# A change to a kernel

A Trainium2 kernel in Tile for eight cores. Each change is traced through the code before it is run; then its result is given, and at the end why.

## The inputs

From the reference program:

~~~python
kernel_name = 'mk_adj_ffn_d1_adj_r2_2548f5'
_drawn_inputs = setup_float32
def setup_float32(seed: int=0):
    np.random.seed(seed)
    _w = jnp.asarray
    def _rec_inputs():
        import jax
        import jax.numpy as jnp
        _gk = jax.random.key(0)
        x = -0.0002928 + 1 * jax.random.normal(jax.random.fold_in(_gk, 1), (8192, 128), jnp.float32)
        _w = (1.0 + jnp.arange(8192, dtype=jnp.float32)) ** (-0.5)
        _w = _w / _w.mean()
        _pij = jnp.clip(0.000488281 * _w[:, None] * _w[None, :], 0.0, 1.0)
        _a = jax.random.uniform(jax.random.fold_in(_gk, 2), (8192, 8192)) < _pij
        _a = jnp.logical_or(_a, jnp.eye(8192, dtype=bool))
        _af = _a.astype(jnp.float32)
        _af = _af * jax.random.uniform(jax.random.fold_in(_gk, 3), (8192, 8192), jnp.float32, 0.05, 6.10351e-05)
        adj = _af
        return (x, adj)
    x, adj = _rec_inputs()
    def _L0_gnn_setup():
        import jax, jax.numpy as jnp
        import numpy as np
        N_NODES = 8192
        D_FEAT = 128
        key = jax.random.key(0)
        k1, k2, k3, k4 = jax.random.split(key, 4)
        X = jax.random.normal(k1, (N_NODES, D_FEAT), dtype=jnp.float32)
        A_hat = jax.random.uniform(k2, (N_NODES, N_NODES), dtype=jnp.float32) / N_NODES
        w = jax.random.uniform(k3, (N_NODES,), dtype=jnp.float32)
        W_agg = jax.random.normal(k4, (D_FEAT, D_FEAT), dtype=jnp.float32) / np.sqrt(D_FEAT)
        return {'X': X, 'A_hat': A_hat, 'w': w, 'W_agg': W_agg}
    _L0_gnn_all = _L0_gnn_setup()
    _L0_gnn_in = {k: v for k, v in _L0_gnn_all.items() if k in ('w', 'W_agg')}
    del _L0_gnn_all
    def _L0_ffn_setup():
        import jax, jax.numpy as jnp
        import numpy as np
        C = 128
        HID = 512
        E = 8
        TEMP = 1.0
        key = jax.random.key(0)
        ks = jax.random.split(key, 7)
        x = jax.random.normal(ks[0], (8, 8192, C), dtype=jnp.float32)
        W1 = jax.random.normal(ks[1], (C, HID), dtype=jnp.float32) * 0.02
        b1 = jnp.zeros((HID,), dtype=jnp.float32)
        Wg = jax.random.normal(ks[2], (HID, E), dtype=jnp.float32) * 0.02
        bg = jnp.zeros((E,), dtype=jnp.float32)
        Wd = jax.random.normal(ks[3], (E, HID, C), dtype=jnp.float32) * 0.02
        bd = jnp.zeros((E, C), dtype=jnp.float32)
        return {'x': x, 'W1': W1, 'b1': b1, 'Wg': Wg, 'bg': bg, 'Wd': Wd, 'bd': bd}
    _L0_ffn_all = _L0_ffn_setup()
    _L0_ffn_in = {k: v for k, v in _L0_ffn_all.items() if k in ('W1', 'b1', 'Wg', 'bg', 'Wd', 'bd')}
    del _L0_ffn_all
    return {'x': x, 'adj': adj, 'L0_gnn_w': _L0_gnn_in['w'], 'L0_gnn_W_agg': _L0_gnn_in['W_agg'], 'L0_ffn_W1': _L0_ffn_in['W1'], 'L0_ffn_b1': _L0_ffn_in['b1'], 'L0_ffn_Wg': _L0_ffn_in['Wg'], 'L0_ffn_bg': _L0_ffn_in['bg'], 'L0_ffn_Wd': _L0_ffn_in['Wd'], 'L0_ffn_bd': _L0_ffn_in['bd']}
def setup_float32(seed=0):
    import zlib
    import numpy as np
    out = dict(_drawn_inputs(seed))
    spreads = {'L0_ffn_b1': (0.0, 0.8), 'L0_ffn_bg': (0.0, 0.594), 'L0_ffn_bd': (0.0, 0.8)}
    factors = {'L0_ffn_W1': 6.929, 'L0_ffn_Wg': 6.729, 'L0_ffn_Wd': 8.0}
    for name, (base, spread) in spreads.items():
        noise = np.random.default_rng([zlib.crc32(name.encode()), seed]).standard_normal(out[name].shape)
        drawn = base * np.exp(spread * noise) if base else spread * noise
        out[name] = jnp.asarray(drawn.astype(out[name].dtype))
    for name, factor in factors.items():
        out[name] = (out[name] * factor).astype(out[name].dtype)
    return out
def setup_inputs():
    return {k: jnp.asarray(v).astype(jnp.bfloat16) for k, v in setup_float32(0).items()}
~~~

## The kernel

This version passes the check below. Parts that the changes do not touch are left out, as marked.

~~~python
import numpy as np
import concourse.bass as bass
import concourse.tile as tile
from concourse import mybir
from concourse.libnrt import (
    PhysicalAddress,
    get_dma_mask_from_physical,
    logical_to_physical_core_id,
)
F32 = mybir.dt.float32
BF16 = mybir.dt.bfloat16
F16 = mybir.dt.float16
I32 = mybir.dt.int32
U32 = mybir.dt.uint32
ACTF = mybir.ActivationFunctionType
ALU = mybir.AluOpType
AX = mybir.AxisListType
N = 8192
D = 128
HID = 512
E = 8
ROWS = N // 8
NT = ROWS // 128
# ... lines 24 to 31 stand in the diff
        "L0_gnn_w": (("core_a", "core_b", "hbm"),),
    }
def kernel(tc, ins, outs):
    nc = tc.nc
    x, adj = ins["x"], ins["adj"]
    out = outs[0]
    ET = mybir.EngineType
    ident_dram = nc.inline_tensor(np.eye(128, dtype=np.float32), name="ident_c")
    iota_dram = nc.inline_tensor(
        np.tile(np.arange(8, dtype=np.float32), (128, 1)), name="iota_c"
    )
    from contextlib import ExitStack
# ... lines 44 to 53 stand in the diff
        ps_m = ep(tc.psum_pool(name="ps_m", bufs=2))
        ep(tc.manual_schedule(engines={ET.PE, ET.Activation, ET.DVE, ET.SP, ET.Pool}))
        pid_a = nc.scalar.partition_id()
        pid_s = nc.sync.partition_id()
        pid_g = nc.gpsimd.partition_id()
        xq = x.rearrange("(q r) d -> q r d", q=4)
        xo = const.tile([128, NS, D], BF16, name="xo")
        for q in range(4):
            eng, pid = ((nc.scalar, pid_a), (nc.sync, pid_s))[q % 2]
            eng.dma_start(
                out=xo[32 * q : 32 * q + 32].rearrange("p (c e) d -> p c (e d)", e=2),
                in_=xq[q, bass.ds(pid * (32 * NS) + 32 * LOC, 32 * NS), :].rearrange(
                    "(c j e) d -> j c (e d)", j=32, e=2
                ),
            )
        ident = const.tile([128, 128], F32, name="ident")
        nc.scalar.dma_start(out=ident[:], in_=ident_dram[:])
        xs = const.tile([128, 64, D], BF16, name="xs")
        def load_xs(t0, n):
            for q in range(4):
                nc.sync.dma_start(
                    out=xs[32 * q : 32 * q + 32, t0 : t0 + n, :].rearrange(
                        "p (c e) d -> p c (e d)", e=2
                    ),
                    in_=xq[q, 32 * t0 : 32 * (t0 + n), :].rearrange(
                        "(c j e) d -> j c (e d)", j=32, e=2
                    ),
                )
        a_tiles = []
        def load_a(ci, f0):
            t0, nt, F = CHUNKS[ci]
            a = apool.tile([128, 4096], BF16, name="a")
            for q in range(4):
                nc.sync.dma_start(
                    out=a[32 * q : 32 * q + 32, 0 : nt * 4 * F].rearrange(
                        "p (g f) -> p g f", f=F
                    ),
                    in_=adj[
                        t0 * 128 : (t0 + nt) * 128,
                        q * 2048 + f0 : q * 2048 + f0 + F,
                    ].rearrange("(i g) f -> i g f", i=32),
                )
            a_tiles.append(a)
        PIECES = [
            (ci, f0) for ci in range(len(CHUNKS)) for f0 in range(0, 2048, CHUNKS[ci][2])
        ]
        xr = const.tile([128, NT, D], BF16, name="xr")
        gw = const.tile([128, NT], BF16, name="gw")
        wagg = const.tile([128, D], BF16, name="wagg")
        w1 = const.tile([128, HID], BF16, name="w1")
        b1 = const.tile([128, 4], BF16, name="b1")
        wg = const.tile([128, 4, E], BF16, name="wg")
        bg = const.tile([128, E], BF16, name="bg")
        bd = const.tile([E, D], BF16, name="bd")
# ... lines 108 to 119 stand in the diff
        nc.vector.memset(warm[:], 0.0)
        one = const.tile([128, 1], F32, name="one")
        nc.vector.memset(one[:], 1.0)
        nc.scalar.activation(one[:], one[:], ACTF.Sqrt)
        pool_loads = [
            (xr[:, t0 : t0 + nt, :].rearrange("p t d -> p (t d)"),
             x[bass.ds(pid_g * ROWS + t0 * 128, nt * 128), :].rearrange(
                 "(p t) d -> p (t d)", t=nt))
            for t0, nt, _ in CHUNKS
        ] + [
            (gw[:, t0 : t0 + nt],
             ins["L0_gnn_w"][t0 * 128 : (t0 + nt) * 128].rearrange("(p t) -> p t", t=nt))
            for t0, nt, _ in CHUNKS
        ]
        for o_, i_ in pool_loads:
            nc.gpsimd.dma_start(out=o_, in_=i_)
        def load_weights():
            nc.gpsimd.dma_start(out=wagg[:], in_=ins["L0_gnn_W_agg"][:, :])
            nc.gpsimd.dma_start(out=w1[:], in_=ins["L0_ffn_W1"][:, :])
            nc.gpsimd.dma_start(
                out=b1[:], in_=ins["L0_ffn_b1"][:].rearrange("(p h) -> p h", h=4)
            )
            nc.gpsimd.dma_start(
                out=wg[:], in_=ins["L0_ffn_Wg"][:, :].rearrange("(p h) e -> p h e", h=4)
            )
            nc.gpsimd.dma_start(
                out=bg[:], in_=ins["L0_ffn_bg"][:].unsqueeze(0).broadcast_to([128, E])
            )
            nc.gpsimd.dma_start(out=bd[:], in_=ins["L0_ffn_bd"][:, :])
            nc.gpsimd.dma_start(out=iota8[:], in_=iota_dram[:])
        def rstd(dst, var, n):
# ... lines 151 to 167 stand in the diff
        mv_o = const.tile([128, NS, 2], F32, name="mv_o")
        bs_l = const.tile([128, LOC, 6], F32, name="bs_l")
        mv_l = const.tile([128, LOC, 2], F32, name="mv_l")
        def bn(src, bs, lo, hi):
            for t in range(lo, hi):
                nc.vector.bn_stats(bs[:, t, :], src[:, t, :])
        def aggr(bs, mv, lo, hi):
            for t in range(lo, hi):
                nc.vector.bn_aggr(mv[:, t, :], bs[:, t, :])
        def root(mv, st, lo, hi):
            nc.vector.tensor_scalar(st[:, lo:hi], mv[:, lo:hi, 1], EPS, None, ALU.add)
            nc.scalar.activation(st[:, lo:hi], st[:, lo:hi], ACTF.Sqrt)
        def finish(mv, st, n, lo, hi):
            nc.vector.reciprocal(st[:, lo:hi], st[:, lo:hi])
            nc.vector.scalar_tensor_tensor(
                st[:, n + lo : n + hi], mv[:, lo:hi, 0], -1.0, st[:, lo:hi],
                ALU.mult, ALU.mult,
            )
        bn(xo, bs_o, 0, NS)
        aggr(bs_o, mv_o, 0, NS)
        root(mv_o, st_own, 0, NS)
        bn(xs, bs_l, 0, 3)
        finish(mv_o, st_own, NS, 0, NS)
        pst = ps_m.tile([128, 128], F32, name="pst", tag="m")
        nc.tensor.transpose(pst[0 : 2 * NS, :], st_own[:], ident[:])
        st_snd = const.tile([2 * NS, 128], F32, name="st_snd")
        bn(xs, bs_l, 3, 6)
        nc.vector.tensor_copy(st_snd[:], pst[0 : 2 * NS, :])
# ... lines 196 to 226 stand in the diff
        xn = const.tile([128, 64, D], F16, name="xn")
        st_all = const.tile([128, 8, 2 * NS], F32, name="st_all")
        def normalise(t):
            if t < LOC:
                rr, nb = st_loc[:, t : t + 1], st_loc[:, LOC + t : LOC + t + 1]
            else:
                r, k = (t - LOC) // NS, (t - LOC) % NS
                rr, nb = st_all[:, r, k : k + 1], st_all[:, r, NS + k : NS + k + 1]
            if t % 2 == 0:
                nc.scalar.activation(
                    xn[:, t, :], xs[:, t, :], ACTF.Identity, bias=nb, scale=rr
                )
            else:
                nc.gpsimd.tensor_scalar(
                    xn[:, t, :], xs[:, t, :], rr, nb, ALU.mult, ALU.add
                )
        st_rcv = const.tile([2 * NS, 8, 128], F32, name="st_rcv")
        with tc.collective(replica_groups=GROUPS, shared_outs=[st_rcv[:]], sems=1) as cc:
            (rs,) = cc.sems
            inc = cc.remote_dma_broadcast_einops(
                st_rcv[:], st_snd[:], remote_sem=rs, repeat="R p f -> S p R f"
# ... lines 248 to 265 stand in the diff
        th = const.tile([128, NT], F32, name="th")
        sg = const.tile([128, NT], F32, name="sg")
        oms = const.tile([128, NT], F32, name="oms")
# ... lines 269 to 523 stand in the diff
            for arm in tc.SwitchCoreId([ET.Pool]):
                lg_ = arm.logical
                rank = lg_ % 8
                phys = [
                    logical_to_physical_core_id(
                        lg_ - rank + r, arm.node_id_4 & 1, trn_type="TRN2"
                    )
                    for r in range(8)
                ]
                masks = [get_dma_mask_from_physical(phys[r], phys[0]) for r in range(8)]
                total = sum(m.bit_count() for m in masks[1:])
                outv = out.rearrange("(r n) d -> r n d", r=8)
                def store(t0, nt, lo, hi, src):
                    nc.gpsimd.dma_start(
                        out=outv[lo:hi, t0 * 128 : (t0 + nt) * 128, :].rearrange(
                            "r (p t) d -> p r (t d)", t=nt
                        ),
                        in_=src.rearrange("p r t d -> p r (t d)"),
                    )
                if rank == 0:
                    cc.wait_entry_barrier(synchronizes=[land[:]])
                    for (s0, sn), ls in zip(SENDS, cc.sems):
                        mine = [c for c in CHUNKS if s0 <= c[0] < s0 + sn]
                        for t0, nt, _ in mine:
                            store(t0, nt, 0, 1, osb[:, t0 : t0 + nt, :].unsqueeze(1))
                        cc.wait_inc(ls, total, acquire=[land[:, :, s0 : s0 + sn, :]])
                        for t0, nt, _ in mine:
                            store(t0, nt, 1, 8, land[:, 1:8, t0 : t0 + nt, :])
                else:
                    pa0 = PhysicalAddress.from_phys(phys[0])
                    for (s0, sn), ls in zip(SENDS, cc.sems):
                        cc.remote_dma(
                            land[:, rank, s0 : s0 + sn, :],
                            osb[:, s0 : s0 + sn, :],
# ... lines 558 to 562 left out
~~~

## The check

Each version is built for the chip and then run in the instruction-level simulator with its race detector on. The run must end, and the outputs must be finite and agree with the reference within bounds. A version can fail by a data race, a semaphore race, a deadlock, NaN or inf, wrong values, a read of memory that it has not written, or a refusal by the build. The simulator fills memory that was never written with NaN and refuses most reads of bytes that still belong to an earlier tile. Tile gives a tile its slot at its first write; tiles of one tag take their slots in the order in which the code first writes them, while other ready work may be reordered; a deadlock over slots is found when the kernel is built. The race detector takes semaphore waits and drains, with what follows from them, as order. Queue order serves between TensorE's matmuls and transposes, except in the row-tile case below; on another engine it does not order a compute instruction's write after an earlier compute instruction's read, whatever the distance. It also counts as data races, when nothing orders them, two engines on one PSUM bank and 32-partition quadrant, reads included; two matmuls from different row tiles of one tiling mode into one bank and quadrant; and two Pool instructions in which different Q7 cores both read or both write the same 16 partitions, the cores being counted from each operand's start partition. A wait on an engine's compute instruction covers its earlier compute instructions. Most reads of SBUF or PSUM bytes last written under another tensor's name are refused, padding included.

## Change 1, to the kernel above

~~~diff
--- before.py
+++ after.py
@@ -24,8 +24,66 @@
 EPS = 1e-5
 GROUPS = [list(range(8))]
 LOC = 16
+MAXR = 256
+APOOL, ATPOOL = 6, 5
 NS = (64 - LOC) // 8
-CHUNKS = [(0, 3, 256), (3, 2, 512), (5, 2, 512), (7, 1, 512)]
+CHUNKS = [(0, 2, 512), (2, 2, 512), (4, 2, 512), (6, 1, 512), (7, 1, 512)]
+class Plan:
+    HOP = 0.17
+    def __init__(self, free, slots):
+        self.ops, self.free, self.slots = [], dict(free), dict(slots)
+    def add(self, eng, dur, prio, emit, deps=(), acq=(), rel=(), after=0.0, lat=0.0):
+        op = dict(eng=eng, dur=dur, prio=(prio, len(self.ops)), emit=emit, acq=acq,
+                  rel=rel, deps=[d for d in deps if d is not None], after=after, lat=lat,
+                  start=None)
+        self.ops.append(op)
+        return op
+    def run(self):
+        todo, slots, rels, free = list(self.ops), dict(self.slots), [], dict(self.free)
+        now, order = 0.0, []
+        while todo:
+            for t, p in [r for r in rels if r[0] <= now + 1e-9]:
+                slots[p] += 1
+            rels = [r for r in rels if r[0] > now + 1e-9]
+            nxt = [r[0] for r in rels]
+            busy = set()
+            for op in sorted(todo, key=lambda o: o["prio"]):
+                if op["eng"] in busy:
+                    continue
+                if any(d["start"] is None for d in op["deps"]):
+                    if op["eng"] == "SP":
+                        busy.add("SP")
+                    continue
+                ready = max(
+                    [op["after"], free[op["eng"]]]
+                    + [d["start"] + d["dur"] + d["lat"] + (self.HOP if d["eng"] != op["eng"] else 0.06)
+                       for d in op["deps"]]
+                )
+                if ready > now + 1e-9:
+                    nxt.append(ready)
+                    if op["eng"] == "SP":
+                        busy.add("SP")
+                    continue
+                if any(slots[p] <= 0 for p in op["acq"]):
+                    if op["eng"] == "SP":
+                        busy.add("SP")
+                    continue
+                for p in op["acq"]:
+                    slots[p] -= 1
+                op["start"] = now
+                free[op["eng"]] = now + op["dur"]
+                for p in op["rel"]:
+                    rels.append((now + op["dur"] + self.HOP, p))
+                    nxt.append(now + op["dur"] + self.HOP)
+                nxt.append(now + op["dur"])
+                busy.add(op["eng"])
+                order.append(op)
+                todo.remove(op)
+            if todo:
+                nxt = [t for t in nxt if t > now + 1e-9]
+                assert nxt, "the plan cannot run"
+                now = min(nxt)
+        return order
 def input_shard_spec():
     return {
         "adj": (("core_a", "core_b", "hbm"), None),
@@ -44,10 +102,11 @@
     with ExitStack() as es:
         ep = es.enter_context
         const = ep(tc.sbuf_pool(name="const", bufs=1))
-        apool = ep(tc.sbuf_pool(name="apool", bufs=6))
-        atpool = ep(tc.sbuf_pool(name="atpool", bufs=5))
+        apool = ep(tc.sbuf_pool(name="apool", bufs=APOOL))
+        atpool = ep(tc.sbuf_pool(name="atpool", bufs=ATPOOL))
         wk = ep(tc.sbuf_pool(name="wk", bufs=2))
         sm = ep(tc.sbuf_pool(name="sm", bufs=3))
+        zp = ep(tc.sbuf_pool(name="zp", bufs=3))
         ps_y = ep(tc.psum_pool(name="ps_y", bufs=2))
         ps_e = ep(tc.psum_pool(name="ps_e", bufs=2))
         ps_h = ep(tc.psum_pool(name="ps_h", bufs=2))
@@ -108,12 +167,6 @@
         wd = const.tile([128, E, 4, D], BF16, name="wd")
         iota8 = const.tile([128, 8], F32, name="iota8")
         load_xs(0, LOC)
-        load_a(*PIECES[0])
-        load_a(*PIECES[1])
-        load_xs(LOC, 16)
-        load_a(*PIECES[2])
-        load_a(*PIECES[3])
-        load_xs(LOC + 16, 48 - LOC)
         mhalf = const.tile([128, 8], F32, name="mhalf")
         nc.gpsimd.memset(mhalf[:], -0.5)
         warm = const.tile([128, 512], BF16, name="warm")
@@ -151,17 +204,6 @@
             ve = sm.tile([128, 8], F32, name="ve")
             nc.gpsimd.tensor_scalar(ve[:, 0:n], var, EPS, None, ALU.add)
             nc.gpsimd.tensor_tensor(dst, ve[:, 0:n], mhalf[:, 0:n], ALU.pow)
-        def stats8(src, st):
-            bs = sm.tile([128, 8, 6], F32, name="bs")
-            mv = sm.tile([128, 8, 2], F32, name="mv")
-            for t in range(8):
-                nc.vector.bn_stats(bs[:, t, :], src[:, t, :])
-            for t in range(8):
-                nc.vector.bn_aggr(mv[:, t, :], bs[:, t, :])
-            rstd(st[:, 0:8], mv[:, :, 1], 8)
-            nc.vector.scalar_tensor_tensor(
-                st[:, 8:16], mv[:, :, 0], -1.0, st[:, 0:8], ALU.mult, ALU.mult
-            )
         st_own = const.tile([128, 2 * NS], F32, name="st_own")
         st_loc = const.tile([128, 2 * LOC], F32, name="st_loc")
         bs_o = const.tile([128, NS, 6], F32, name="bs_o")
@@ -196,31 +238,24 @@
         bn(xs, bs_l, 6, 8)
         aggr(bs_l, mv_l, 0, 8)
         root(mv_l, st_loc, 0, 8)
-        bn(xs, bs_l, 8, 10)
         finish(mv_l, st_loc, LOC, 0, 8)
-        bn(xs, bs_l, 10, LOC)
-        aggr(bs_l, mv_l, 8, LOC)
-        root(mv_l, st_loc, 8, LOC)
         identb = const.tile([128, 128], F16, name="identb")
         at_tiles = {}
-        def transpose_a(i):
+        def transpose_a(i, part, parts):
             ci, f0 = PIECES[i]
             t0, nt, F = CHUNKS[ci]
-            a = a_tiles[i]
             n = nt * 4 * F
-            at = atpool.tile([128, 4096], BF16, name="at")
-            nc.vector.transpose(
-                at[:, 0:n].bitcast(I32).rearrange(
-                    "p (c b i) -> p b c i", c=F // 64, b=nt * 4
-                ),
-                a[:, 0:n].bitcast(I32).rearrange(
-                    "p (b c i) -> p b c i", b=nt * 4, c=F // 64
-                ),
-            )
-            at_tiles[i] = at
-        transpose_a(0)
-        finish(mv_l, st_loc, LOC, 8, LOC)
-        transpose_a(1)
+            if part == 0:
+                at_tiles[i] = atpool.tile([128, 4096], BF16, name="at")
+            c = F // 64 // parts
+            src = a_tiles[i][:, 0:n].bitcast(I32).rearrange(
+                "p (b c i) -> p b c i", b=nt * 4, c=F // 64
+            )
+            dst = at_tiles[i][:, 0:n].bitcast(I32).rearrange(
+                "p (c b i) -> p b c i", c=F // 64, b=nt * 4
+            )
+            cs = slice(part * c, part * c + c)
+            nc.vector.transpose(dst[:, :, cs, :], src[:, :, cs, :])
         pw = ps_y.tile([128, 512], F32, name="pw", tag="py")
         for i in range(12):
             nc.tensor.matmul(pw[:], warm[:, 0:128], warm[:], start=True, stop=True)
@@ -248,18 +283,7 @@
             )
             cc.wait_inc(rs, inc, acquire=[st_rcv[:]])
         load_weights()
-        for t in range(LOC):
-            normalise(t)
         nc.scalar.activation(identb[:], ident[:], ACTF.Copy)
-        def gathered():
-            pst2 = ps_m.tile([128, 8, 2 * NS], F32, name="pst2", tag="m")
-            for r in range(8):
-                nc.tensor.transpose(
-                    pst2[:, r, :], st_rcv[:, r, :], ident[0 : 2 * NS, 0 : 2 * NS]
-                )
-            nc.vector.tensor_copy(st_all[:], pst2[:])
-            for t in range(LOC, 64):
-                normalise(t)
         w1p = const.tile([128, 4, 128], BF16, name="w1p")
         b1f = const.tile([128, 4], F32, name="b1f")
         st_r = const.tile([128, 16], F32, name="st_r")
@@ -269,255 +293,367 @@
         al = const.tile([128, NT], F32, name="al")
         be = const.tile([128, NT], F32, name="be")
         base = const.tile([128, NT, D], F32, name="base")
-        def prep1():
-            stats8(xr, st_r)
-            nc.scalar.activation(th[:], gw[:], ACTF.Tanh, scale=0.5)
+        osb = const.tile([128, NT, D], BF16, name="osb")
+        plan = Plan(
+            dict(SP=0.0, DMA=0.0, V=10.6, A=10.6, P=12.0, G=13.0),
+            dict(a=APOOL, at=ATPOOL, py=2, ph=2, pe=2, m=2, z=3),
+        )
+        add = plan.add
+        piece_ld, xs_ld = [], {}
+        def add_xs(t0, n, prio):
+            op = add("SP", n * 0.0993, prio, lambda: t0 and load_xs(t0, n), lat=2.0, after=2.5)
+            for t in range(t0, t0 + n):
+                xs_ld[t] = op
+        def add_piece(i):
+            ci, f0 = PIECES[i]
+            _, nt, F = CHUNKS[ci]
+            piece_ld.append(
+                add("SP", max(2.25, nt * F * 0.0031), i, lambda: load_a(ci, f0),
+                    acq=["a"], lat=2.0)
+            )
+        add_xs(0, LOC, -1)
+        xs_at = {0: (LOC, 24), 2: (32, 16), 3: (48, 16)}
+        for i in range(len(PIECES)):
+            add_piece(i)
+            if i in xs_at:
+                add_xs(*xs_at[i], i)
+            if i == 4:
+                wd_ld = add(
+                    "SP", 3.2, i,
+                    lambda: nc.sync.dma_start(
+                        out=wd[:],
+                        in_=ins["L0_ffn_Wd"][:, :, :].rearrange(
+                            "e (p h) d -> p e h d", h=4
+                        ),
+                    ),
+                    lat=2.0,
+                )
+        def gather_pe():
+            pst2 = ps_m.tile([128, 8, 2 * NS], F32, name="pst2", tag="m")
+            for r in range(8):
+                nc.tensor.transpose(
+                    pst2[:, r, :], st_rcv[:, r, :], ident[0 : 2 * NS, 0 : 2 * NS]
+                )
+            hold["pst2"] = pst2
+        hold = {}
+        g1 = add("P", 0.5, -3, gather_pe, acq=["m"], after=15.0)
+        g2 = add(
+            "V", 0.2, -3, lambda: nc.vector.tensor_copy(st_all[:], hold["pst2"][:]),
+            [g1], rel=["m"],
+        )
+        def loc2():
+            bn(xs, bs_l, 8, LOC)
+            aggr(bs_l, mv_l, 8, LOC)
+            nc.vector.tensor_scalar(
+                st_loc[:, 8:LOC], mv_l[:, 8:LOC, 1], EPS, None, ALU.add
+            )
+        l1 = add("V", 2.6, -3, loc2)
+        l2 = add("A", 0.1, -3, lambda: nc.scalar.activation(
+            st_loc[:, 8:LOC], st_loc[:, 8:LOC], ACTF.Sqrt), [l1])
+        l3 = add("V", 0.3, -3, lambda: finish(mv_l, st_loc, LOC, 8, LOC), [l2])
+        xn_op = {}
+        for t in range(64):
+            xn_op[t] = add(
+                "AG"[t % 2], (0.387, 0.421)[t % 2], -2 + t / 64,
+                lambda t=t: normalise(t),
+                [xs_ld[t], g2 if t >= LOC else l3 if t >= 8 else None], after=10.6,
+            )
+        bs_r = const.tile([128, NT, 6], F32, name="bs_r")
+        mv_r = const.tile([128, NT, 2], F32, name="mv_r")
+        pr = [
+            add("V", 0.404, 0.5 + j / 8, lambda j=j: bn(xr, bs_r, 2 * j, 2 * j + 2))
+            for j in range(4)
+        ]
+        pr.append(add("V", 0.85, 0.9, lambda: (
+            aggr(bs_r, mv_r, 0, NT),
+            nc.vector.tensor_scalar(st_r[:, 0:8], mv_r[:, :, 1], EPS, None, ALU.add),
+        ), pr))
+        pr_a = add("A", 0.1, -2, lambda: nc.scalar.activation(
+            st_r[:, 0:8], st_r[:, 0:8], ACTF.Sqrt), [pr[-1]])
+        pr_v = add("V", 0.3, 0.5, lambda: finish(mv_r, st_r, 8, 0, 8), [pr_a])
+        pr_t = add("A", 1.4, 0.4, lambda: nc.scalar.activation(
+            th[:], gw[:], ACTF.Tanh, scale=0.5), [pr_a, xn_op[62]])
+        def coeffs():
+            nc.gpsimd.tensor_scalar(sg[:], th[:], 0.5, 0.5, ALU.mult, ALU.add)
+            nc.gpsimd.tensor_scalar(oms[:], th[:], -0.5, 0.5, ALU.mult, ALU.add)
+            nc.gpsimd.tensor_mul(al[:], oms[:], st_r[:, 0:8])
+            nc.gpsimd.tensor_scalar(al[:], al[:], 1.0, None, ALU.add)
+            nc.gpsimd.tensor_mul(be[:], oms[:], st_r[:, 8:16])
+        pr_c = add("G", 1.2, 0.4, coeffs, [pr_t, pr_v])
+        def base_t(t):
+            nc.gpsimd.tensor_scalar(
+                base[:, t, :], xr[:, t, :], al[:, t : t + 1], be[:, t : t + 1],
+                ALU.mult, ALU.add,
+            )
+        base_op = [
+            add("G", 0.43, 0.45 + t * 0.5, lambda t=t: base_t(t), [pr_c])
+            for t in range(NT)
+        ]
+        def weights_pool():
             nc.gpsimd.tensor_copy(w1p[:], w1[:].rearrange("c (p h) -> c h p", h=4))
             nc.gpsimd.tensor_copy(b1f[:], b1[:])
-        def prep2():
-            nc.vector.tensor_scalar(sg[:], th[:], 0.5, 0.5, ALU.mult, ALU.add)
-            nc.vector.tensor_scalar(oms[:], th[:], -0.5, 0.5, ALU.mult, ALU.add)
-            nc.vector.tensor_mul(al[:], oms[:], st_r[:, 0:8])
-            nc.vector.tensor_scalar(al[:], al[:], 1.0, None, ALU.add)
-            nc.vector.tensor_mul(be[:], oms[:], st_r[:, 8:16])
-            for t in range(NT):
-                nc.gpsimd.tensor_scalar(
-                    base[:, t, :], xr[:, t, :], al[:, t : t + 1], be[:, t : t + 1],
-                    ALU.mult, ALU.add,
-                )
-        osb = const.tile([128, NT, D], BF16, name="osb")
-        def ffn_stages(ci, py):
+        w_op = add("G", 0.8, 0.3, weights_pool, [xn_op[63]])
+        def add_ffn(ci, py, last, prev2):
             t0, nt, F = CHUNKS[ci]
             R = nt * 128
+            pr0 = 100 * ci + 50
             st = {}
-            def s_yt():
-                yt = wk.tile([128, 384], BF16, name="yt")
+            def yt_():
+                yt = wk.tile([128, MAXR], BF16, name="yt")
                 nc.scalar.activation(
                     yt[:, 0:R].rearrange("p (t i b) -> p b t i", t=nt, b=4),
-                    py[:, 0:R].rearrange("p (b t i) -> p b t i", t=nt, b=4),
+                    py["t"][:, 0:R].rearrange("p (b t i) -> p b t i", t=nt, b=4),
                     ACTF.Copy,
                 )
                 st["yt"] = yt
-            def s_agg():
-                pa = ps_m.tile([128, 384], F32, name="pa", tag="m")
-                t1 = wk.tile([128, 384], F32, name="t1")
+            o_yt = add("A", 0.05 + 0.107 * nt, pr0, yt_, [last, prev2], rel=["py"])
+            def agg_():
+                st["pa"] = pa = ps_m.tile([128, MAXR], F32, name="pa", tag="m")
                 for k in range(nt):
                     sl = slice(128 * k, 128 * k + 128)
                     nc.tensor.matmul(
                         pa[:, sl], st["yt"][:, sl], wagg[:], start=True, stop=True
                     )
+            o_agg = add("P", 0.13 * nt, pr0, agg_, [o_yt], acq=["m"])
+            def relu_():
+                st["t1"] = t1 = wk.tile([128, MAXR], F32, name="t1")
                 for k in range(nt):
                     sl = slice(128 * k, 128 * k + 128)
                     nc.scalar.activation(
-                        t1[:, sl], pa[:, sl], ACTF.Relu, scale=sg[:, t0 + k : t0 + k + 1]
-                    )
-                x1 = wk.tile([128, 384], F32, name="x1")
+                        t1[:, sl], st["pa"][:, sl], ACTF.Relu,
+                        scale=sg[:, t0 + k : t0 + k + 1],
+                    )
+            o_relu = add("A", 0.251 * nt, pr0, relu_, [o_agg, pr_c], rel=["m"])
+            def x1_():
+                st["x1"] = x1 = wk.tile([128, MAXR], F32, name="x1")
                 nc.vector.tensor_add(
-                    x1[:, 0:R], t1[:, 0:R],
+                    x1[:, 0:R], st["t1"][:, 0:R],
                     base[:, t0 : t0 + nt, :].rearrange("p t d -> p (t d)"),
                 )
-                bs = sm.tile([128, 8, 6], F32, name="bs")
-                mv = sm.tile([128, 8, 2], F32, name="mv")
+                bs = sm.tile([128, 2, 6], F32, name="bs")
+                st["mv"] = mv = sm.tile([128, 2, 2], F32, name="mv")
                 for k in range(nt):
                     nc.vector.bn_stats(bs[:, k, :], x1[:, 128 * k : 128 * k + 128])
                 for k in range(nt):
                     nc.vector.bn_aggr(mv[:, k, :], bs[:, k, :])
-                r2 = sm.tile([128, 4], F32, name="r2")
-                rstd(r2[:, 0:nt], mv[:, 0:nt, 1], nt)
-                st.update(x1=x1, mv=mv, r2=r2)
-            def s_xt():
-                xn2 = wk.tile([128, 384], F16, name="xn2")
-                pt = ps_m.tile([128, 384], F16, name="pt", tag="m")
+            o_x1 = add("V", 0.32 + 0.41 * nt, pr0, x1_,
+                       [o_relu] + base_op[t0 : t0 + nt])
+            def pow_():
+                st["r2"] = r2 = sm.tile([128, 4], F32, name="r2")
+                rstd(r2[:, 0:nt], st["mv"][:, 0:nt, 1], nt)
+            o_pow = add("G", 0.63 + 0.16 * nt, pr0 - 60, pow_, [o_x1])
+            def xn2_():
+                st["xn2"] = xn2 = wk.tile([128, MAXR], F16, name="xn2")
                 for k in range(nt):
                     sl = slice(128 * k, 128 * k + 128)
                     nc.vector.tensor_scalar(
                         xn2[:, sl], st["x1"][:, sl], st["mv"][:, k, 0:1],
                         st["r2"][:, k : k + 1], ALU.subtract, ALU.mult,
                     )
+            o_xn2 = add("V", 0.256 * nt, pr0, xn2_, [o_pow])
+            def tr_():
+                st["pt"] = pt = ps_m.tile([128, MAXR], F16, name="pt", tag="m")
                 for k in range(nt):
                     sl = slice(128 * k, 128 * k + 128)
-                    nc.tensor.transpose(pt[:, sl], xn2[:, sl], identb[:])
-                xT = wk.tile([128, 384], F16, name="xT")
-                nc.vector.tensor_copy(xT[:, 0:R], pt[:, 0:R])
-                st["xT"] = xT
-            def s_w1():
-                hs = wk.tile([128, 4, 384], F16, name="hs")
-                g = 512 // R
-                for h0 in range(0, 4, g):
-                    n = min(g, 4 - h0)
-                    ph = ps_h.tile([128, 512], F32, name="ph")
-                    for j in range(n):
+                    nc.tensor.transpose(pt[:, sl], st["xn2"][:, sl], identb[:])
+            o_tr = add("P", 0.13 * nt, pr0, tr_, [o_xn2], acq=["m"])
+            def xT_():
+                st["xT"] = xT = wk.tile([128, MAXR], F16, name="xT")
+                nc.scalar.activation(xT[:, 0:R], st["pt"][:, 0:R], ACTF.Copy)
+            o_xT = add("A", 0.05 + 0.107 * nt, pr0, xT_, [o_tr], rel=["m"])
+            g = 512 // R
+            gelus = []
+            for h0 in range(0, 4, g):
+                def w1_(h0=h0):
+                    st["ph", h0] = ph = ps_h.tile([128, 512], F32, name="ph")
+                    for j in range(g):
                         nc.tensor.matmul(
                             ph[:, R * j : R * j + R], w1p[:, h0 + j, :],
                             st["xT"][:, 0:R], start=True, stop=True,
                         )
-                    for j in range(n):
+                def gelu_(h0=h0):
+                    if h0 == 0:
+                        st["hs"] = wk.tile([128, 4, MAXR], F16, name="hs")
+                    for j in range(g):
                         nc.scalar.activation(
-                            hs[:, h0 + j, 0:R], ph[:, R * j : R * j + R], ACTF.Gelu,
+                            st["hs"][:, h0 + j, 0:R],
+                            st["ph", h0][:, R * j : R * j + R], ACTF.Gelu,
                             bias=b1f[:, h0 + j : h0 + j + 1],
                         )
-                st["hs"] = hs
-            def s_gate():
-                hs = st["hs"]
-                pg = ps_m.tile([128, 3, E], F32, name="pg", tag="m")
+                o_w1 = add("P", 0.3, pr0, w1_, [o_xT, w_op], acq=["ph"])
+                gelus.append(
+                    add("A", g * (0.144 + 0.107 * nt), pr0, gelu_, [o_w1], rel=["ph"])
+                )
+            def gate_():
+                st["pg"] = pg = ps_m.tile([128, 2, E], F32, name="pg", tag="m")
                 for k in range(nt):
                     for h in range(4):
                         nc.tensor.matmul(
-                            pg[:, k, :], hs[:, h, 128 * k : 128 * k + 128], wg[:, h, :],
-                            start=h == 0, stop=h == 3,
+                            pg[:, k, :], st["hs"][:, h, 128 * k : 128 * k + 128],
+                            wg[:, h, :], start=h == 0, stop=h == 3,
                         )
-                lg = sm.tile([128, 3, E], F32, name="lg")
+            o_gate = add("P", 0.27 * nt, pr0, gate_, gelus, acq=["m"])
+            def lg_():
+                st["lg"] = lg = sm.tile([128, 2, E], F32, name="lg")
                 nc.vector.tensor_add(
-                    lg[:, 0:nt, :], pg[:, 0:nt, :],
+                    lg[:, 0:nt, :], st["pg"][:, 0:nt, :],
                     bg[:].unsqueeze(1).broadcast_to([128, nt, E]),
                 )
-                mx = sm.tile([128, 3, 8], F32, name="mx")
-                ix = sm.tile([128, 3, 8], U32, name="ix")
+                st["mx"] = mx = sm.tile([128, 2, 8], F32, name="mx")
+                st["ix"] = ix = sm.tile([128, 2, 8], U32, name="ix")
                 for k in range(nt):
                     nc.vector.max(mx[:, k, :], lg[:, k, :])
-                ld = sm.tile([128, 3, E], F32, name="ld")
+                st["ld"] = ld = sm.tile([128, 2, E], F32, name="ld")
                 nc.vector.tensor_sub(
                     ld[:, 0:nt, :], lg[:, 0:nt, :],
                     mx[:, 0:nt, 0:1].broadcast_to([128, nt, E]),
                 )
-                et = sm.tile([128, 3, E], F32, name="et")
-                nc.scalar.activation(et[:, 0:nt], ld[:, 0:nt], ACTF.Tanh, scale=0.5)
                 for k in range(nt):
                     nc.vector.max_index(ix[:, k, :], mx[:, k, :], lg[:, k, :])
-                ixf = sm.tile([128, 3, 1], F32, name="ixf")
-                nc.vector.tensor_copy(ixf[:, 0:nt], ix[:, 0:nt, 0:1])
-                oh = sm.tile([128, 3, E], F32, name="oh")
+            o_lg = add("V", 0.42 + 0.16 * nt, pr0, lg_, [o_gate], rel=["m"])
+            def tanh_():
+                st["et"] = et = sm.tile([128, 2, E], F32, name="et")
+                nc.scalar.activation(
+                    et[:, 0:nt], st["ld"][:, 0:nt], ACTF.Tanh, scale=0.5
+                )
+            o_tanh = add("A", 0.11, pr0, tanh_, [o_lg])
+            def oh_():
+                ixf = sm.tile([128, 2, 1], F32, name="ixf")
+                nc.vector.tensor_copy(ixf[:, 0:nt], st["ix"][:, 0:nt, 0:1])
+                st["oh"] = oh = sm.tile([128, 2, E], F32, name="oh")
                 nc.vector.tensor_tensor(
                     oh[:, 0:nt], iota8[:].unsqueeze(1).broadcast_to([128, nt, E]),
                     ixf[:, 0:nt].broadcast_to([128, nt, E]), ALU.is_equal,
                 )
-                dn = sm.tile([128, 3, E], F32, name="dn")
+            o_oh = add("V", 0.3, pr0, oh_, [o_lg])
+            def sel_():
+                et = st["et"]
+                dn = sm.tile([128, 2, E], F32, name="dn")
                 nc.vector.tensor_scalar(
                     dn[:, 0:nt], et[:, 0:nt], -1.0, 1.0, ALU.mult, ALU.add
                 )
                 nc.vector.reciprocal(dn[:, 0:nt], dn[:, 0:nt])
-                ex = sm.tile([128, 3, E], F32, name="ex")
+                ex = sm.tile([128, 2, E], F32, name="ex")
                 nc.vector.scalar_tensor_tensor(
                     ex[:, 0:nt], et[:, 0:nt], 1.0, dn[:, 0:nt], ALU.add, ALU.mult
                 )
-                sme = sm.tile([128, 3, 1], F32, name="sme")
+                sme = sm.tile([128, 2, 1], F32, name="sme")
                 nc.vector.reduce_sum(sme[:, 0:nt], ex[:, 0:nt], axis=AX.X)
                 nc.vector.reciprocal(sme[:, 0:nt], sme[:, 0:nt])
-                m = sm.tile([128, 3, E], F32, name="m")
+                st["m"] = m = sm.tile([128, 2, E], F32, name="m")
                 nc.vector.tensor_mul(
-                    m[:, 0:nt], oh[:, 0:nt], sme[:, 0:nt].broadcast_to([128, nt, E])
-                )
-                mb = sm.tile([128, 3, E], F16, name="mb")
-                nc.vector.tensor_copy(mb[:, 0:nt], m[:, 0:nt])
-                st["m"], st["mb"] = m, mb
-            def s_bd():
-                pm = ps_m.tile([128, 384], F16, name="pm", tag="m")
+                    m[:, 0:nt], st["oh"][:, 0:nt],
+                    sme[:, 0:nt].broadcast_to([128, nt, E]),
+                )
+            o_sel = add("V", 1.25, pr0, sel_, [o_tanh, o_oh])
+            def mb_():
+                st["mb"] = mb = sm.tile([128, 2, E], F16, name="mb")
+                nc.gpsimd.tensor_copy(mb[:, 0:nt], st["m"][:, 0:nt])
+            o_mb = add("G", 0.2, pr0 - 60, mb_, [o_sel])
+            def pm_():
+                st["pm"] = pm = ps_m.tile([128, MAXR], F16, name="pm", tag="m")
                 for k in range(nt):
                     nc.tensor.transpose(
                         pm[0:E, 128 * k : 128 * k + 128], st["mb"][:, k, :], identb[:]
                     )
-                mT = sm.tile([E, 384], F16, name="mT")
-                nc.scalar.activation(mT[:, 0:R], pm[0:E, 0:R], ACTF.Copy)
-                pb = ps_m.tile([128, 384], F32, name="pb", tag="m")
+            o_pm = add("P", 0.13 * nt, pr0, pm_, [o_mb], acq=["m"])
+            def mT_():
+                st["mT"] = mT = sm.tile([E, MAXR], F16, name="mT")
+                nc.scalar.activation(mT[:, 0:R], st["pm"][0:E, 0:R], ACTF.Copy)
+            o_mT = add("A", 0.05 + 0.107 * nt, pr0, mT_, [o_pm], rel=["m"])
+            def pb_():
+                st["pb"] = pb = ps_m.tile([128, MAXR], F32, name="pb", tag="m")
                 for k in range(nt):
                     sl = slice(128 * k, 128 * k + 128)
-                    nc.tensor.matmul(pb[:, sl], mT[:, sl], bd[:], start=True, stop=True)
-                x1b = wk.tile([128, 384], F32, name="x1b")
-                nc.vector.tensor_add(x1b[:, 0:R], st["x1"][:, 0:R], pb[:, 0:R])
-                st["x1b"] = x1b
-            def s_down(k, half):
-                pe = ps_e.tile([128, 4, D], F32, name="pe")
-                for h in range(4):
                     nc.tensor.matmul(
-                        pe[:], st["hs"][:, h, 128 * k : 128 * k + 128],
-                        wd[:, 4 * half : 4 * half + 4, h, :],
-                        start=h == 0, stop=h == 3,
-                    )
-                st["pe", k, half] = pe
-            def s_evac(k, half):
-                if half == 0:
-                    st["z", k] = wk.tile([128, E, D], BF16, name="z")
-                z = st["z", k]
-                pe = st["pe", k, half]
-                for j in range(4):
-                    e = 4 * half + j
-                    nc.scalar.activation(
-                        z[:, e, :], pe[:, j, :], ACTF.Copy, scale=st["m"][:, k, e : e + 1]
-                    )
-            def s_sum(k):
-                z = st["z", k]
-                nc.vector.tensor_add(z[:, 0:4, :], z[:, 0:4, :], z[:, 4:8, :])
-                nc.vector.tensor_add(z[:, 0:2, :], z[:, 0:2, :], z[:, 2:4, :])
-                nc.vector.tensor_add(z[:, 0, :], z[:, 0, :], z[:, 1, :])
-                nc.vector.tensor_add(
-                    osb[:, t0 + k, :], st["x1b"][:, 128 * k : 128 * k + 128], z[:, 0, :]
-                )
-            halves = [(k, h) for k in range(nt) for h in range(2)]
-            stages = [[s_agg], [], [s_xt], [s_w1], [s_gate, lambda: s_down(0, 0)]]
-            for j in range(1, len(halves) + 1):
-                fs = []
-                if j < len(halves):
-                    fs.append(lambda j=j: s_down(*halves[j]))
-                if j == 2:
-                    fs.append(s_bd)
-                fs.append(lambda j=j: s_evac(*halves[j - 1]))
-                if halves[j - 1][1] == 1:
-                    fs.append(lambda j=j: s_sum(halves[j - 1][0]))
-                stages.append(fs)
-            return s_yt, stages
-        LOOK = 2
-        n_loaded = 4
-        pending = []
+                        pb[:, sl], st["mT"][:, sl], bd[:], start=True, stop=True
+                    )
+            o_pb = add("P", 0.13 * nt, pr0, pb_, [o_mT], acq=["m"])
+            def x1b_():
+                st["x1b"] = x1b = wk.tile([128, MAXR], F32, name="x1b")
+                nc.vector.tensor_add(x1b[:, 0:R], st["x1"][:, 0:R], st["pb"][:, 0:R])
+            o_x1b = add("V", 0.07 + 0.133 * nt, pr0, x1b_, [o_pb], rel=["m"])
+            for k in range(nt):
+                ev = []
+                for half in range(2):
+                    def down_(k=k, half=half):
+                        st["pe", k, half] = pe = ps_e.tile([128, 4, D], F32, name="pe")
+                        for h in range(4):
+                            nc.tensor.matmul(
+                                pe[:], st["hs"][:, h, 128 * k : 128 * k + 128],
+                                wd[:, 4 * half : 4 * half + 4, h, :],
+                                start=h == 0, stop=h == 3,
+                            )
+                    def evac_(k=k, half=half):
+                        if half == 0:
+                            st["z", k] = zp.tile([128, E, D], BF16, name="z")
+                        for j in range(4):
+                            e = 4 * half + j
+                            nc.scalar.activation(
+                                st["z", k][:, e, :], st["pe", k, half][:, j, :],
+                                ACTF.Copy, scale=st["m"][:, k, e : e + 1],
+                            )
+                    o_d = add("P", 1.07, pr0, down_, gelus + [wd_ld], acq=["pe"])
+                    ev.append(
+                        add("A", 1.0, pr0, evac_, [o_d, o_sel],
+                            acq=["z"] if half == 0 else [], rel=["pe"])
+                    )
+                def sum_(k=k):
+                    z = st["z", k]
+                    nc.vector.tensor_add(z[:, 0:4, :], z[:, 0:4, :], z[:, 4:8, :])
+                    nc.vector.tensor_add(z[:, 0:2, :], z[:, 0:2, :], z[:, 2:4, :])
+                    nc.vector.tensor_add(z[:, 0, :], z[:, 0, :], z[:, 1, :])
+                    nc.vector.tensor_add(
+                        osb[:, t0 + k, :], st["x1b"][:, 128 * k : 128 * k + 128],
+                        z[:, 0, :],
+                    )
+                o_sum = add("V", 1.25, pr0, sum_, ev + [o_x1b], rel=["z"])
+            return o_sum
         i_piece = 0
+        done = [None, None]
         for ci, (t0, nt, F) in enumerate(CHUNKS):
             R = nt * 128
-            tp = F // 32
-            py = ps_y.tile([128, 512], F32, name="py")
+            py = {}
+            last = None
             for f0 in range(0, 2048, F):
-                while n_loaded < min(len(PIECES), i_piece + 6):
-                    load_a(*PIECES[n_loaded])
-                    n_loaded += 1
-                    if n_loaded == 8:
-                        nc.sync.dma_start(
-                            out=wd[:],
-                            in_=ins["L0_ffn_Wd"][:, :, :].rearrange(
-                                "e (p h) d -> p e h d", h=4
-                            ),
+                i = i_piece
+                parts = max(1, nt * F // 512)
+                n8 = F // 256
+                tr = []
+                for part in range(parts):
+                    tr.append(
+                        add("V", 0.07 + nt * F * 2 / parts / 960, 100 * ci + i,
+                            lambda i=i, part=part, parts=parts: transpose_a(i, part, parts),
+                            [piece_ld[i]] + tr[-1:],
+                            acq=["at"] if part == 0 else [],
+                            rel=["a"] if part == parts - 1 else [])
+                    )
+                for u in range(n8):
+                    def mm(i=i, u=u, f0=f0, F=F, R=R, py=py):
+                        if f0 == 0 and u == 0:
+                            py["t"] = ps_y.tile([128, 512], F32, name="py")
+                        atv = at_tiles[i][:, 0 : R // 32 * F].rearrange(
+                            "p (c n e) -> p c e n", c=F // 64, e=2
                         )
-                for j in range(i_piece, min(len(PIECES), i_piece + LOOK + 1)):
-                    if j not in at_tiles:
-                        transpose_a(j)
-                atv = at_tiles[i_piece][:, 0 : nt * 4 * F].rearrange(
-                    "p (c n e) -> p c e n", c=F // 64, e=2
-                )
-                for u in range(tp // 8):
-                    for v in range(8):
-                        t = f0 // 32 + u * 8 + v
-                        w = u * 8 + v
-                        nc.tensor.matmul(
-                            py[:, 0:R], xn[:, t, :], atv[:, w // 2, w % 2, :],
-                            start=t == 0, stop=t == 63,
-                        )
-                    slot = (f0 // 32) // 8 + u
-                    if ci == 0 and slot == 0:
-                        gathered()
-                    if ci == 0 and slot == 4:
-                        prep1()
-                    if ci == 0 and slot == 6:
-                        prep2()
-                    if pending:
-                        n = -(-len(pending) // (8 - slot)) if slot >= 4 else 1
-                        for _ in range(n):
-                            for f in pending.pop(0):
-                                f()
+                        for w in range(u * 8, u * 8 + 8):
+                            t = f0 // 32 + w
+                            nc.tensor.matmul(
+                                py["t"][:, 0:R], xn[:, t, :], atv[:, w // 2, w % 2, :],
+                                start=t == 0, stop=t == 63,
+                            )
+                    tt = range(f0 // 32 + u * 8, f0 // 32 + u * 8 + 8)
+                    last = add(
+                        "P", 8 * (R * 0.000513 + 0.002), 100 * ci + i, mm,
+                        [last, tr[(u + 1) * parts // n8 - 1]] + [xn_op[t] for t in tt],
+                        acq=["py"] if f0 == 0 and u == 0 else [],
+                        rel=["at"] if u == n8 - 1 else [],
+                    )
                 i_piece += 1
-            s_yt, pending = ffn_stages(ci, py)
-            s_yt()
-        for fs in pending:
-            for f in fs:
-                f()
+            done.append(add_ffn(ci, py, last, done[-2]))
+        for op in plan.run():
+            op["emit"]()
         land = const.tile([128, 8, NT, D], BF16, name="land")
-        SENDS = [(0, 5), (5, 2), (7, 1)]
+        SENDS = [(0, 4), (4, 2), (6, 1), (7, 1)]
         with tc.collective(
             replica_groups=GROUPS, shared_outs=[land[:]], sems=len(SENDS)
         ) as cc:
~~~

### Trace

1. The diff, hunk by hunk.
   - Constants: `MAXR = 256`, `APOOL, ATPOOL = 6, 5`, five `CHUNKS` with F=512 throughout, and a Python class `Plan` that orders emission.
   - Pools: `a` and `at` keep 6 and 5 slots. New `zp` (bufs=3) takes over `z` from `wk`.
   - Early loads of pieces 0 to 3 and `xs` 16 to 63 are removed, with `stats8`.
   - Statistics for local tiles 8 to 15 move into the plan. `transpose_a` gains `part, parts`.
   - Direct `normalise` calls and `gathered` become plan ops, as do `prep1`, `prep2` and the FFN stages. `bs_r` and `mv_r` are new. Coefficients move to Pool, `xT` to ScalarE, `mb` to Pool.
   - `SENDS` becomes four groups, so four collective semaphores.

2. Does `Plan` emit a consumer before its producer? An op with an unstarted dependency hits `if any(d["start"] is None ...)` and is skipped; otherwise `ready` is at least the producer's `start + dur`. `order.append(op)` happens at start, so every listed producer comes earlier. `todo.remove(op)` compares dicts, but `prio` holds the unique `len(self.ops)`, so comparison stops there and removes the right one. The question is then only whether the dependency lists are complete.

3. Slots: could the emitted order need a slot whose release comes later? A release is credited at `now + op["dur"] + self.HOP` of the releasing op, so that op is already emitted when a later acquirer starts. `a`: acquired by the load, released on the last transpose part; parts are chained by `tr[-1:]`. `at`: acquired at part 0, released at `u == n8 - 1`, chained by `last`. `py`: released by `yt_`, its only reader. `ph`: by its gelu. `pe`: by `evac_`. For `m`, `pst2`, `pa`, `pt`, `pg`, `pm`, `pb` each have one reading op, carrying `rel=["m"]`. Tiles `pw` and `pst` use slots of `py` and `m` but their accesses precede the plan. Slots come from a free pool, so out-of-order release between two `m` tiles does no harm. No cycle.

4. `wk` has 2 slots and no plan entry. `done` starts `[None, None]`; chunk 2 receives `done[-2]` = chunk 0's last sum, chunk 4 receives chunk 2's. `o_yt` carries it, and every other FFN op descends from `o_yt`, so no third `wk` tile is born while the first is in use. The first `k`'s sum also reads `x1b`: it has equal priority, a smaller index and earlier evacuations, so it precedes the last sum. `sm` has 3 slots for the same two live chunks. Closed.

5. `z`: `evac_` half 1 has no `acq`, so it could be emitted while half 0 is blocked on a slot, and `st["z", k]` would be missing. That needs three `z` tiles awaiting sums. A sum waits on its two 1.0 evacuations and on the chain `mb`, `pm`, `mT`, `pb`, `x1b`, around 2 to 4 units with hops and PE contention. `mT` precedes evacuations on ScalarE by index, and FFN vector ops of chunk ci outrank transposes of ci+1 (100ci+50 against 100ci+104). Two `k` per chunk give two tiles; the next chunk's evacuations come after its 64 matmuls and whole gate chain. Unlikely to reach three.

6. Piece loads. `PIECES` has 5×4=20 entries. SP ops are kept in priority order by `busy.add("SP")`, so `a_tiles.append(a)` matches index i. `xs_at = {0: (LOC, 24), 2: (32, 16), 3: (48, 16)}` loads 16 to 39, 32 to 47, 48 to 63: tiles 32 to 39 are written twice. Does a reader fall between? `xs_ld[t] = op` is overwritten by the second, so `normalise(32..39)` is emitted after both. The row formula `32 * t0 : 32 * (t0 + n)` puts row 64c+2j+e at tile t0+2c+e, so both write equal bytes. The Trainium skill says two DMAs through one engine are unordered and need the completion semaphore; Tile tracks the write-after-write and emits that wait. Wasted bandwidth, no wrong value. All 64 tiles are covered, since `load_xs(0, LOC)` stays and the plan's t0=0 op emits nothing.

7. Transpose parts. nt=2: n=4096, b=8, c=8, `parts`=2, c per part 4. Part 0 writes destination c 0..3, contiguous int32 0..1023; part 1 writes c 4..7. Matmul u=0 reads `w // 2` = 0..3 and depends on `tr[2//2-1]` = `tr[0]`; u=1 reads 4..7 after `tr[1]`. nt=1: n=2048, parts 1, u=0 gets `tr[-1]`, the only one, and u=1 gets `tr[0]`. The view length `R // 32 * F` is 4096 or 2048, equal to what was written. Access patterns keep three free dims, and the b, c block order is the same on both sides.

8. Matmul indices: f0=0,u=0 covers t 0..7; f0=1024,u=1 covers 40..47; f0=1536,u=1 covers 56..63, `stop` at 63. The group is chained by `last`, alone in its `py` bank. `mm` binds loop values as defaults, so late binding does no harm. The row map (4i+b)·nt+t in `yt_` fits nt=2 and 1, and `xr`, `gw` and `store` use the same `(p t)` split.

9. Statistics. `normalise(t)` for t<8 uses `finish(..., 0, 8)`, retained before the plan; t 8..15 depends on `l3`; t≥16 on `g2`. `loc2`, `l2`, `l3` write columns 8..15 and 24..31 of `st_loc`. `gather_pe` reads `st_rcv` after `cc.wait_inc(rs, inc, acquire=[st_rcv[:]])`. `bs_r`: j=0..3 writes 0..7, then `aggr` and sqrt; `finish` fills `st_r[:, 8:16]`. `coeffs` depends on `pr_t` and `pr_v`, so all operands exist.

10. Moved engines. Pool now does `coeffs` and `mb`, all SBUF to SBUF from partition 0, so each Q7 core keeps its own 16 partitions. ScalarE evacuating `pt` as f16 only reads PSUM; the Trainium skill allows reads of any dtype at an element-aligned address and restricts writes. Pool never touches PSUM: `mb` reads `st["m"]` in SBUF. Scalar operands `al`, `be`, `sg` are F32 columns.

11. FFN shapes. R=256: g=2, h0 in 0,2, 2×256 fp32 fills one 2 KiB bank. R=128: g=4, 4×128. `hs` is created at h0=0, emitted first by index. `pg` is 2×8; `pe` 4×128 fp32, one bank. PSUM stays 2+2+2+2 banks. Chunks with nt=1 read only `0:R` and `0:nt`, all written. `max_index` moves ahead of tanh but keeps its inputs; `sel_` waits on `o_tanh` and `o_oh`.

12. Space: `z` grows from 4 to 6 KiB, `wk` shrinks by 2×3328 bytes, `bs_r` and `mv_r` add 256 bytes. Net less.

13. Sends: group (0,4) holds chunks t0=0 and 2; (4,2), (6,1), (7,1) hold one each. Sender and receiver both loop over `SENDS` with one semaphore per group, and `total` counts seven senders each time. The remaining `remote_dma` arguments are left out. All `osb` sums are emitted before the collective.

14. Weighing: nothing certain was found. The double load of `xs` 32 to 39 is redundant, and the `z` ordering hole needs a backlog the durations do not produce. The riskiest new access is matmul u=0 reading half of `at` while part 1 is still being written; `tr[(u + 1) * parts // n8 - 1]` and the disjoint c ranges close it. Forecast: it passes.

Verdict before the run: it passes the check (chance of passing: 82 in 100).

### Result

The version passed the check.

## Why change 1 passed

A near version read memory that it had not written, or went out of bounds:

~~~text
concourse.bass_interp.WorkerFailure: Worker process crashed during simulation: 1 (exit code 1), 2 (exit code 1), 3 (exit code 1), 4 (exit code 1), 5 (exit code 1), 6 (exit code 1), 7 (exit code 1), 8 (exit code 1)
Worker 1 raised RuntimeError: Attempt to read data for sbuf tensor xs_139 (id: 8) accessed memory that's uninitialized
(The other workers' errors are in this exception's `raised`, and on stderr.)
~~~

From that version to this one:

~~~diff
--- before.py
+++ after.py
@@ -167,4 +167,5 @@
         wd = const.tile([128, E, 4, D], BF16, name="wd")
         iota8 = const.tile([128, 8], F32, name="iota8")
+        load_xs(0, LOC)
         mhalf = const.tile([128, 8], F32, name="mhalf")
         nc.gpsimd.memset(mhalf[:], -0.5)
@@ -301,5 +302,5 @@
         piece_ld, xs_ld = [], {}
         def add_xs(t0, n, prio):
-            op = add("SP", n * 0.0993, prio, lambda: load_xs(t0, n), lat=2.0, after=2.5)
+            op = add("SP", n * 0.0993, prio, lambda: t0 and load_xs(t0, n), lat=2.0, after=2.5)
             for t in range(t0, t0 + n):
                 xs_ld[t] = op
~~~

The easiest place to break was the first sixteen tiles of `xs`. The change moves the loading of tiles 16 to 63 of `xs` into the plan, and the plan emits nothing until `for op in plan.run()`. Yet `bn(xs, bs_l, 0, 3)`, `bn(xs, bs_l, 3, 6)` and `bn(xs, bs_l, 6, 8)` still stand as direct code ahead of the plan. They read tiles 0 to 7. In the passing version `load_xs(0, LOC)` remains directly after the `wd` and `iota8` tiles, so the writes precede those reads in traced order, and Tile makes the reads wait for the DMAs. The plan's entry for t0=0 is then only a time marker: `lambda: t0 and load_xs(t0, n)` returns 0 and issues nothing.

The near version lacked the early `load_xs(0, LOC)`, and its `add_xs` lambda called `load_xs(t0, n)` without the guard. All loads of tiles 0 to 15 were therefore emitted inside the plan, after the first `bn` calls. Its message names `xs_139` as the sbuf tensor read while uninitialized, which fits `bn_stats` on tiles 0 to 2, the first reads of `xs` in traced order. Tile tracks dependencies in the order traced, so a later write gives an earlier read nothing to wait for.

On a chip. No chip run of this version is shown, and a pass in the simulator leaves that open.

The trace in hindsight. Step 6 reached the deciding line, "`load_xs(0, LOC)` stays and the plan's t0=0 op emits nothing", but used it only for coverage. Step 9 checked `normalise` and `loc2` and did not name the pre-plan `bn(xs, bs_l, 0, 3)` that needs that load.

Step 6 is right in "loads 16 to 39, 32 to 47, 48 to 63: tiles 32 to 39 are written twice". `(LOC, 24)` is a start and a count, which gives 16 to 39; `(32, 16)` gives 32 to 47, and the overlap is 8 tiles.

Step 5 is too strong in "`mT` precedes evacuations on ScalarE by index". The index decides only between ops that are ready, and the first evacuation needs only its matmuls, `sel_` and a `z` slot, while `mT` also waits for `mb` and `pm`. Its figure 100ci+104 is exact only for ci=0: the first transpose of chunk ci+1 has priority 104(ci+1), which still ranks behind 100ci+50.

Step 5 rested on estimated durations; the pass settles that no missing `st["z", k]` arose in this plan. Step 13 rested partly on left-out `remote_dma` arguments.

To carry over. When loads move from direct code into a deferred emission list, list every direct read of that buffer that still stands before the list is emitted, and check that its bytes are written by code traced earlier.
